# A change to a kernel

A Trainium2 kernel in Tile. Each change is traced through the code before it is run; then its result is given, and at the end why.

## The inputs

The reference program's inputs, by name, type and shape:

~~~text
x: float32 [16, 512, 512]
ctx_768: float32 [16, 120, 384]
g_xattn: float32 [1]
g_ffn: float32 [1]
L0_xattn_Wq: float32 [512, 512]
L0_xattn_bq: float32 [512]
L0_xattn_Wk: float32 [384, 512]
L0_xattn_bk: float32 [512]
L0_xattn_Wv: float32 [384, 512]
L0_xattn_bv: float32 [512]
L0_xattn_Wo: float32 [512, 512]
L0_xattn_bo: float32 [512]
L0_ffn_weight_q: int8 [512, 512]
L0_ffn_weight_scale: float32 [512]
L0_ffn_bias: float32 [512]
~~~

## The kernel

This version passes the check below.

~~~python
from contextlib import ExitStack
import concourse.bass as bass
import concourse.tile as tile
from concourse import mybir, bass_isa
from concourse.masks import make_identity
from concourse._compat import with_exitstack
FP = mybir.dt.float32
HP = mybir.dt.float16
I8 = mybir.dt.int8
I32 = mybir.dt.int32
AF = mybir.ActivationFunctionType
ALU = mybir.AluOpType
AX = mybir.AxisListType
PSUM = bass.MemoryType.PSUM
B, S, D, DC, KV = 16, 512, 512, 384, 120
NS = S // 128
NJ = 4
NG = 4
CQ = D // 128
CK = DC // 128
MAGIC = 12582912.0
PERIOD = 43.0
PBUFS = 4
XBUFS = 4
QSBUFS = 4
XQ_SHARED = False
MSH = 2.0 ** -15
EXPMASK = 0x7F800000
@with_exitstack
def flamingo(ctx, tc, x, y, g_x, g_f, Wq, bq, Wk, bk, Wv, bv, Wo, bo, w8, wsc, fb, out):
    nc = tc.nc
    act, dve, pool, pe, sp = nc.scalar, nc.vector, nc.gpsimd, nc.tensor, nc.sync
    cp = ctx.enter_context(tc.tile_pool(name="const", bufs=1))
    xp = ctx.enter_context(tc.tile_pool(name="xp", bufs=XBUFS))
    fp = ctx.enter_context(tc.tile_pool(name="fp", bufs=2))
    ffp = ctx.enter_context(tc.tile_pool(name="ffp", bufs=4))
    hp = ctx.enter_context(tc.tile_pool(name="hp", bufs=1))
    qsp = ctx.enter_context(tc.tile_pool(name="qsp", bufs=QSBUFS))
    pp = ctx.enter_context(tc.tile_pool(name="pp", bufs=PBUFS))
    op = ctx.enter_context(tc.tile_pool(name="op", bufs=4))
    sm = ctx.enter_context(tc.tile_pool(name="sm", bufs=3))
    ps_s = ctx.enter_context(tc.tile_pool(name="ps_s", bufs=2, space=PSUM))
    ps_o = ctx.enter_context(tc.tile_pool(name="ps_o", bufs=1, space=PSUM))
    ps_g = ctx.enter_context(tc.tile_pool(name="ps_g", bufs=2, space=PSUM))
    x_v = x.rearrange("b (p s) d -> b p s d", s=NS)
    o_v = out.rearrange("b (p s) d -> b p s d", s=NS)
    xt = {}
    def load_x(b):
        xt[b] = xp.tile([128, NS, D], FP, tag="x", name=f"x{b}")
        sp.dma_start(out=xt[b], in_=x_v[b])
    load_x(0)
    wf_q = [pp.tile([128, 2, D], FP, tag="P", name=f"wfq{i}") for i in range(2)]
    for i in range(2):
        act.dma_start(out=wf_q[i], in_=Wq[256 * i : 256 * i + 256, :].rearrange("(c p) n -> p c n", p=128))
    bias3 = cp.tile([128, 3, NJ], FP)
    for i, v in enumerate((bq, bk, bv)):
        act.dma_start(out=bias3[:, i, :], in_=v.rearrange("(j p) -> p j", p=128))
    gates = cp.tile([128, 2], FP)
    act.dma_start(out=gates[:, 0:1], in_=g_x.partition_broadcast(128))
    act.dma_start(out=gates[:, 1:2], in_=g_f.partition_broadcast(128))
    tg = cp.tile([128, 2], FP)
    act.activation(tg, gates, AF.Tanh)
    mhalf = cp.tile([128, NS], FP)
    pool.memset(mhalf, -0.5)
    magic = cp.tile([128, 1], FP)
    pool.memset(magic, MAGIC)
    ident = cp.tile([128, 128], HP)
    make_identity(nc, ident)
    sel = cp.tile([KV, NG, 32], FP)
    pool.memset(sel, 0.0)
    for g in range(NG):
        pool.memset(sel[:, g].rearrange("p (a b) -> p a b", b=NG)[:, :, g : g + 1], 1.0)
    ks = [cp.tile([97, NG, NJ, KV], HP, name=f"ks{i}") for i in range(2)]
    kd = cp.tile([128, NJ, NG, KV], HP)
    pool.memset(kd, 0.0)
    yhl = cp.tile([128, 2, DC], HP)
    for i in range(2):
        pool.memset(ks[i][96:97], -(2.0 ** 15))
    pool.memset(yhl, 0.0)
    stat = cp.tile([128, 8], FP)
    sall = cp.tile([128, 8], FP)
    part = cp.tile([128, 8], FP)
    def amax(dst, src, ax):
        dve.tensor_reduce(dst, src, ax, ALU.max, apply_absolute_value=True)
    for i in range(2):
        amax(part[:, i : i + 1], wf_q[i], AX.XY)
    dve.tensor_tensor(stat[:, 0:1], part[:, 0:1], part[:, 1:2], ALU.max)
    amax(stat[:, 1:2], bias3[:, 0, :], AX.X)
    pool.partition_all_reduce(sall[:, 0:2], stat[:, 0:2], 128, bass_isa.ReduceOp.max)
    def pow2(dst, src):
        dve.tensor_scalar(dst, src, 1e-12, None, ALU.max)
        dve.tensor_single_scalar(dst.bitcast(I32), dst.bitcast(I32), EXPMASK, ALU.bitwise_and)
    tq = cp.tile([128, 1], FP)
    dve.scalar_tensor_tensor(tq, sall[:, 1:2], 1.0 / 512, sall[:, 0:1], ALU.mult, ALU.add)
    p_q = cp.tile([128, 1], FP)
    pow2(p_q, tq)
    s_q = cp.tile([128, 1], FP)
    dve.reciprocal(s_q, p_q)
    dve.tensor_scalar(s_q, s_q, 8.0, None, ALU.mult)
    bq4 = cp.tile([128, NJ], FP)
    dve.tensor_scalar(bq4, bias3[:, 0, :], s_q, 4.0, ALU.mult, ALU.mult)
    w_q = cp.tile([128, 2, CQ, D], HP)
    w_k = cp.tile([128, 2, CK, D], HP)
    w_v = cp.tile([128, 2, CK, D], HP)
    w_o = cp.tile([128, 2, CQ, D], HP)
    def split(wt, c0, n, src, s):
        act.activation(wt[:, 0, c0 : c0 + n, :], src, AF.Copy, scale=s)
        dve.scalar_tensor_tensor(
            wt[:, 1, c0 : c0 + n, :], src, s, wt[:, 0, c0 : c0 + n, :], ALU.mult, ALU.subtract
        )
    for i in range(2):
        split(w_q, 2 * i, 2, wf_q[i], s_q)
    y_f = y.rearrange("b k d -> (b k d)").rearrange("(p f) -> p f", p=128)
    NYF = B * KV * DC // 128
    yp = cp.tile([128, 6], FP)
    for i in range(6):
        yt = qsp.tile([128, NYF // 6], FP, tag="qs", name=f"ys{i}")
        sp.dma_start(out=yt, in_=y_f[:, i * (NYF // 6) : (i + 1) * (NYF // 6)])
        amax(yp[:, i : i + 1], yt, AX.X)
    amax(stat[:, 7:8], yp, AX.X)
    def load_k(w, nm):
        ts = [pp.tile([128, 2, D], FP, tag="P", name=f"wf{nm}{i}") for i in range(2)]
        act.dma_start(out=ts[0], in_=w[0:256, :].rearrange("(c p) n -> p c n", p=128))
        act.dma_start(out=ts[1][:, 0:1, :], in_=w[256:384, :].rearrange("(c p) n -> p c n", p=128))
        return ts
    wf_k = load_k(Wk, "k")
    wf_v = load_k(Wv, "v")
    for i, ts in ((2, wf_k), (4, wf_v)):
        amax(part[:, i : i + 1], ts[0], AX.XY)
        amax(part[:, i + 1 : i + 2], ts[1][:, 0, :], AX.X)
        dve.tensor_tensor(stat[:, i : i + 1], part[:, i : i + 1], part[:, i + 1 : i + 2], ALU.max)
    amax(stat[:, 3:4], bias3[:, 1, :], AX.X)
    amax(stat[:, 5:6], bias3[:, 2, :], AX.X)
    wf_o = [hp.tile([128, 2, D], FP, tag=t, name=f"wfo{i}") for i, t in enumerate(("oh", "ol"))]
    for j in range(NJ):
        for i in range(2):
            act.dma_start(
                out=wf_o[i][32 * j : 32 * j + 32],
                in_=Wo[128 * j + 64 * i : 128 * j + 64 * i + 64, :].rearrange("(g d) n -> d g n", d=32),
            )
    for i in range(2):
        amax(part[:, i : i + 1], wf_o[i], AX.XY)
    dve.tensor_tensor(stat[:, 6:7], part[:, 0:1], part[:, 1:2], ALU.max)
    pool.partition_all_reduce(sall[:, 2:8], stat[:, 2:8], 128, bass_isa.ReduceOp.max)
    pv = cp.tile([128, 6], FP)
    dve.tensor_scalar(pv[:, 0:1], sall[:, 2:3], 1e-12, None, ALU.max)
    dve.tensor_scalar(pv[:, 1:2], sall[:, 4:5], 1e-12, None, ALU.max)
    dve.tensor_scalar(pv[:, 2:4], sall[:, 6:8], 1e-12, None, ALU.max)
    ay = cp.tile([128, 1], FP)
    dve.tensor_scalar(ay, sall[:, 7:8], float(DC), None, ALU.mult)
    dve.scalar_tensor_tensor(pv[:, 4:5], sall[:, 2:3], ay, sall[:, 3:4], ALU.mult, ALU.add)
    dve.scalar_tensor_tensor(pv[:, 5:6], sall[:, 4:5], ay, sall[:, 5:6], ALU.mult, ALU.add)
    pow2(pv, pv)
    iv = cp.tile([128, 6], FP)
    dve.reciprocal(iv, pv)
    s8 = cp.tile([128, 4], FP)
    dve.tensor_scalar(s8, iv[:, 0:4], 8.0, None, ALU.mult)
    s_y = s8[:, 3:4]
    py64 = cp.tile([128, 1], FP)
    dve.tensor_scalar(py64, pv[:, 3:4], 1.0 / 64, None, ALU.mult)
    s_k = cp.tile([128, 1], FP)
    dve.tensor_scalar(s_k, iv[:, 4:5], 2.0 ** 9, None, ALU.mult)
    c_k = cp.tile([128, 1], FP)
    dve.scalar_tensor_tensor(c_k, pv[:, 0:1], py64, s_k, ALU.mult, ALU.mult)
    c_v = cp.tile([128, 1], FP)
    dve.tensor_tensor(c_v, pv[:, 1:2], py64, ALU.mult)
    bks = cp.tile([128, NJ], FP)
    dve.tensor_scalar(bks, bias3[:, 1, :], s_k, None, ALU.mult)
    s_o = cp.tile([128, 1], FP)
    dve.tensor_scalar(s_o, iv[:, 5:6], 2.0 ** 13, None, ALU.mult)
    c_o = cp.tile([128, 1], FP)
    dve.scalar_tensor_tensor(c_o, pv[:, 5:6], 2.0 ** -16, pv[:, 2:3], ALU.mult, ALU.mult)
    dve.tensor_tensor(c_o, c_o, tg[:, 0:1], ALU.mult)
    e_s = cp.tile([128, 1], FP)
    dve.scalar_tensor_tensor(e_s, pv[:, 4:5], (32.0 ** -0.5) / (32.0 * 512.0), p_q, ALU.mult, ALU.mult)
    split(w_k, 0, 2, wf_k[0], s8[:, 0:1])
    split(w_k, 2, 1, wf_k[1][:, 0:1, :], s8[:, 0:1])
    split(w_v, 0, 2, wf_v[0], s8[:, 1:2])
    split(w_v, 2, 1, wf_v[1][:, 0:1, :], s8[:, 1:2])
    for i in range(2):
        split(w_o, 2 * i, 2, wf_o[i], s8[:, 2:3])
    bvb = cp.tile([KV, D], FP)
    act.dma_start(out=bvb, in_=bv.partition_broadcast(KV))
    bob = cp.tile([128, D], FP)
    act.dma_start(out=bob, in_=bo.partition_broadcast(128))
    wsg = cp.tile([128, D], FP)
    act.dma_start(out=wsg, in_=wsc.partition_broadcast(128))
    fbb = cp.tile([128, D], FP)
    act.dma_start(out=fbb, in_=fb.partition_broadcast(128))
    dve.tensor_scalar(bob, bob, tg[:, 0:1], None, ALU.mult)
    dve.tensor_scalar(wsg, wsg, tg[:, 1:2], None, ALU.mult)
    dve.tensor_scalar(fbb, fbb, tg[:, 1:2], None, ALU.mult)
    w8t = pp.tile([128, CQ * D // 4], I32, tag="P", name="w8t")
    act.dma_start(out=w8t.rearrange("p (c n) -> p c n", c=CQ), in_=w8.rearrange("(c p) n -> p c n", p=128))
    w8h = pp.tile([128, CQ * D], HP, tag="P", name="w8h")
    pool.tensor_copy(w8h, w8t.bitcast(I8))
    w_f = cp.tile([128, CQ * CQ, 128], HP)
    sp.dma_start_transpose(w_f, w8h)
    w_fv = w_f.rearrange("p (o i) n -> p i o n", i=CQ)
    plan = []
    base = [0.0]
    def at(t, f, *args):
        plan.append((base[0] + t, len(plan), f, args))
    def rstd_of(mv, tagp):
        ve = sm.tile([128, NS], FP, tag=tagp + "ve", name="ve")
        pool.tensor_scalar(ve, mv[:, :, 1], 1e-5, None, ALU.add)
        r0 = sm.tile([128, NS], FP, tag=tagp + "r0", name="r0")
        pool.tensor_tensor(r0, ve, mhalf, ALU.pow)
        t = sm.tile([128, NS], FP, tag=tagp + "t", name="t")
        pool.tensor_tensor(t, r0, r0, ALU.mult)
        pool.tensor_tensor(t, t, ve, ALU.mult)
        pool.tensor_scalar(t, t, -0.5, 1.5, ALU.mult, ALU.add)
        return r0, t
    xT, V, QS, qhl, OT = {}, {}, {}, {}, {}
    def plan_A(b):
        box = {}
        def stats(s):
            if box.get("st") is None:
                box["st"] = sm.tile([128, NS, 6], FP, tag="st1", name="st1")
                box["mv"] = sm.tile([128, NS, 2], FP, tag="mv1", name="mv1")
            dve.bn_stats(box["st"][:, s, :], xt[b][:, s, :])
            dve.bn_aggr(box["mv"][:, s, :], box["st"][:, s, :])
        def scal1():
            box["rt"] = rstd_of(box["mv"], "a")
        def scal2():
            box["r4"] = sm.tile([128, NS], FP, tag="r4", name="r4")
            dve.scalar_tensor_tensor(box["r4"], box["rt"][0], 4.0, box["rt"][1], ALU.mult, ALU.mult)
        def norm(s):
            box["xf", s] = ffp.tile([128, D], FP, tag="f", name="xf")
            dve.tensor_scalar(
                box["xf", s], xt[b][:, s, :], box["mv"][:, s, 0:1], box["r4"][:, s : s + 1],
                ALU.subtract, ALU.mult,
            )
        def high(s):
            if box.get("xh") is None:
                box["xh"] = hp.tile([128, NS, D], HP, tag="xh", name="xh")
            act.activation(box["xh"][:, s, :], box["xf", s], AF.Copy)
        def low(s):
            if box.get("xl") is None:
                box["xl"] = hp.tile([128, NS, D], HP, tag="xl", name="xl")
            pool.tensor_tensor(box["xl"][:, s, :], box["xf", s], box["xh"][:, s, :], ALU.subtract)
        def addb(s):
            pool.tensor_tensor(xt[b][:, s, :], xt[b][:, s, :], bob, ALU.add)
        def tr(i):
            t = hp.tile([128, NS * CQ, 128], HP, tag=f"xT{i}", name=f"xT{i}")
            sp.dma_start_transpose(t, box[("xh", "xl")[i]].rearrange("p s d -> p (s d)"))
            xT[b, i] = t.rearrange("d (s c) p -> d c s p", c=CQ)
        if b:
            at(-60, load_x, b)
        for s in range(NS):
            at(-40 + 0.7 * s, stats, s)
        at(-37, scal1)
        at(-35.6, scal2)
        for s in range(NS):
            at(-35.4 + 1.6 * s, norm, s)
            at(-34.9 + 1.6 * s, high, s)
            at(-34.3 + 1.6 * s, low, s)
            at(-9 + 1.25 * s, addb, s)
        at(-28.9, tr, 0)
        at(-27.2, tr, 1)
    def plan_K(b):
        i = b % 2
        box = {}
        def ld():
            box["y"] = hp.tile([KV, DC], FP, tag="y", name="yt")
            sp.dma_start(out=box["y"], in_=y[b])
        def yhigh():
            act.activation(yhl[0:KV, 0, :], box["y"], AF.Copy, scale=s_y[0:KV])
        def ylow():
            dve.scalar_tensor_tensor(
                yhl[0:KV, 1, :], box["y"], s_y[0:KV], yhl[0:KV, 0, :], ALU.mult, ALU.subtract
            )
        def tr():
            box["yT"] = hp.tile([128, 2, CK, 128], HP, tag="yT", name="yT")
            sp.dma_start_transpose(
                box["yT"].rearrange("d h c p -> d (h c) p"), yhl.rearrange("p h d -> p (h d)")
            )
        def kproj():
            yT = box["yT"]
            pk = ps_g.tile([128, NJ, KV], FP, tag="g", name="pk")
            for j in range(NJ):
                n = 0
                for c in range(CK):
                    for (wi, yi) in ((0, 0), (0, 1), (1, 0)):
                        pe.matmul(
                            pk[:, j, :], w_k[:, wi, c, 128 * j : 128 * j + 128], yT[:, yi, c, 0:KV],
                            start=n == 0, stop=n == 3 * CK - 1,
                        )
                        n += 1
            box["pk"] = pk
        def kfull():
            box["kf"] = hp.tile([128, NJ, KV], FP, tag="kf", name="kf")
            dve.scalar_tensor_tensor(
                box["kf"], box["pk"], c_k, bks.unsqueeze(2).to_broadcast([128, NJ, KV]),
                ALU.mult, ALU.add,
            )
        def khigh():
            box["kh"] = hp.tile([128, NJ, KV], HP, tag="kh", name="kh")
            act.activation(box["kh"], box["kf"], AF.Copy)
        def klow():
            box["kl"] = hp.tile([128, NJ, KV], HP, tag="kl", name="kl")
            pool.tensor_tensor(box["kl"], box["kf"], box["kh"], ALU.subtract)
        def dkd(g):
            r = slice(32 * g, 32 * g + 32)
            sp.dma_start(out=kd[r, :, g, :], in_=box["kh"][r])
        def dks(g):
            r = slice(32 * g, 32 * g + 32)
            sp.dma_start(out=ks[i][0:32, g], in_=box["kh"][r])
            sp.dma_start(out=ks[i][32:64, g], in_=box["kh"][r])
            sp.dma_start(out=ks[i][64:96, g], in_=box["kl"][r])
        def vproj():
            yT = box["yT"]
            box["pv"] = pvv = ps_g.tile([KV, D], FP, tag="g", name="pvv")
            n = 0
            for c in range(CK):
                for (yi, wi) in ((0, 0), (0, 1), (1, 0)):
                    pe.matmul(
                        pvv, yT[:, yi, c, 0:KV], w_v[:, wi, c, :], start=n == 0, stop=n == 3 * CK - 1
                    )
                    n += 1
        def vfull():
            V[b] = fp.tile([KV, D], FP, tag="V", name="V")
            dve.scalar_tensor_tensor(V[b], box["pv"], c_v[0:KV], bvb, ALU.mult, ALU.add)
        at(-66, ld)
        at(-50, yhigh)
        at(-49.3, ylow)
        at(-48.5, tr)
        at(-40.5, kproj)
        at(-38.3, kfull)
        at(-37.6, khigh)
        at(-37, klow)
        for g in range(NG):
            at(-36.9 + 0.7 * g, dkd, g)
            at(-26 + 2 * g, dks, g)
        at(-7.0, vproj)
        at(-5.0, vfull)
    def plan_Q(b):
        box = {}
        def proj(j):
            box["p", j] = pq = ps_g.tile([128, S], FP, tag="g", name="pq")
            n = 0
            for c in range(CQ):
                for (wi, xi) in ((0, 0), (0, 1), (1, 0)):
                    pe.matmul(
                        pq.rearrange("p (s t) -> p s t", t=128),
                        w_q[:, wi, c, 128 * j : 128 * j + 128], xT[b, xi][:, c],
                        start=n == 0, stop=n == 3 * CQ - 1,
                    )
                    n += 1
        def high(j):
            if qhl.get(b) is None:
                qhl[b] = fp.tile([128, NJ, S], HP, tag="qh", name="qh")
            act.activation(qhl[b][:, j, :], box["p", j], AF.Identity, bias=bq4[:, j : j + 1])
        def low(j):
            if box.get("ql") is None:
                box["ql"] = hp.tile([128, NJ, S], HP, tag="xl", name="ql")
            dve.scalar_tensor_tensor(
                box["ql"][:, j, :], box["p", j], bq4[:, j : j + 1], qhl[b][:, j, :],
                ALU.add, ALU.subtract,
            )
        def stack(g):
            t = qsp.tile([97, NJ, S], HP, tag="qs", name=f"qs{b}_{g}")
            QS[b, g] = t
            r = slice(32 * g, 32 * g + 32)
            sp.dma_start(out=t[0:32], in_=qhl[b][r])
            sp.dma_start(out=t[32:64], in_=box["ql"][r])
            sp.dma_start(out=t[64:96], in_=qhl[b][r])
        def mx(j, s, n):
            if n == 2:
                pm = ps_s.tile([128, 2, 512], FP, tag="s", name="pm")
            else:
                pm = ps_g.tile([128, 1, 512], FP, tag="g", name="pm")
            box["m", j, s] = pm
            for k in range(n):
                pe.matmul(pm[:, k, 0 : NG * KV], qhl[b][:, j, 128 * (s + k) : 128 * (s + k) + 128],
                          kd[:, j], start=True, stop=True)
        def red(j, s, n):
            if box.get("M") is None:
                box["M"] = sm.tile([128, NS, NG, NJ], FP, tag="M", name="M")
            pm = box["m", j, s][:, :, 0 : NG * KV].rearrange("p s (g k) -> p s g k", k=KV)
            dve.tensor_reduce(box["M"][:, s : s + n, :, j], pm, AX.X, ALU.max)
        def mh():
            box["Mh"] = sm.tile([128, NS, NG * NJ], HP, tag="Mh", name="Mh")
            dve.tensor_scalar(box["Mh"], box["M"].rearrange("p s g j -> p s (g j)"), MSH, None, ALU.mult)
        def mt():
            box["pmt"] = pmt = ps_g.tile([16, S], FP, tag="g", name="pmt")
            for s in range(NS):
                pe.matmul(pmt[:, 128 * s : 128 * s + 128], box["Mh"][:, s, :], ident, start=True, stop=True)
        def me():
            box["mT"] = hp.tile([16, S], HP, tag="mT", name="mT")
            act.activation(box["mT"], box["pmt"], AF.Copy)
        def row(g):
            sp.dma_start(out=QS[b, g][96:97], in_=box["mT"][4 * g : 4 * g + 4, :])
        for j in range(NJ):
            t = -24.6 + 2.7 * j
            at(t, proj, j)
            at(t + 2.7, high, j)
            at(t + 3.3, low, j)
            n = 2 if j < 2 else 1
            for s in range(0, NS, n):
                at(-21 + 1.05 * (NS * j + s), mx, j, s, n)
                at(-20.65 + 1.05 * (NS * j + s), red, j, s, n)
        for g in range(NG):
            at(-13 + 2 * g, stack, g)
            at(-3.2 + 0.66 * g, row, g)
        at(-4.4, mh)
        at(-4.2, mt)
        at(-3.8, me)
    def plan_D(b):
        i = b % 2
        box = {}
        P = {}
        def sc(g, h):
            box["s", g, h] = pss = ps_s.tile([KV, 2, S], FP, tag="s", name="pss")
            for k in range(2):
                j = 2 * h + k
                pe.matmul(pss[:, k, :], ks[i][:, g, j, :], QS[b, g][:, j, :], start=True, stop=True)
        def ex(g, h):
            P[g, h] = pp.tile([KV, 2, S], FP, tag="P", name="P")
            act.activation(P[g, h], box["s", g, h], AF.Exp, scale=e_s[0:KV])
        def av(g):
            if box.get("den") is None:
                box["den"] = ps_o.tile([128, S], FP, tag="den", name="den")
            box["o"] = po = ps_o.tile([128, S], FP, tag="o", name="po")
            for j in range(NJ):
                r = slice(32 * j, 32 * j + 32)
                pe.matmul(po[r], V[b][:, 128 * j + 32 * g : 128 * j + 32 * g + 32],
                          P[g, j // 2][:, j % 2, :], start=True, stop=True, tile_position=(0, 32 * j))
            for j in range(NJ):
                r = slice(32 * j, 32 * j + 32)
                pe.matmul(box["den"][r], sel[:, g, :], P[g, j // 2][:, j % 2, :],
                          start=g == 0, stop=g == NG - 1, tile_position=(0, 32 * j))
        def ev(g):
            box["u", g] = op.tile([128, S], FP, tag="ou", name="ou")
            act.activation(box["u", g], box["o"], AF.Copy, scale=s_o)
        def rec():
            box["rc"] = hp.tile([128, S], FP, tag="rc", name="rc")
            dve.reciprocal(box["rc"], box["den"])
        def shuf(g):
            box["R", g] = ffp.tile([128, D], FP, tag="f", name="R")
            dve.stream_shuffle(box["R", g], box["rc"], [g] * 32)
        def mul(g):
            pool.tensor_tensor(box["u", g], box["u", g], box["R", g], ALU.mult)
        def high(g):
            if OT.get((b, 0)) is None:
                OT[b, 0] = hp.tile([128, NG, S], HP, tag="oh", name="oh")
            act.activation(OT[b, 0][:, g, :], box["u", g], AF.Copy)
        def low(g):
            if OT.get((b, 1)) is None:
                OT[b, 1] = hp.tile([128, NG, S], HP, tag="ol", name="ol")
            pool.tensor_tensor(OT[b, 1][:, g, :], box["u", g], OT[b, 0][:, g, :], ALU.subtract)
        for g in range(NG):
            for h in range(2):
                t = 1.5 + 2.05 * (2 * g + h)
                at(t, sc, g, h)
                at(t + 0.6, ex, g, h)
            at(t + 1.5, av, g)
            at(t + 3.5, ev, g)
            at(22.4 + 0.65 * g, shuf, g)
            tm = (23.0, 24.1, 26.4, 28.7)[g]
            at(tm, mul, g)
            at(tm + 1.3, high, g)
            at((25.3, 27.6, 29.9, 31.0)[g], low, g)
        at(19, rec)
    def plan_W(b):
        box = {}
        def wo(p, g):
            if g == 0:
                box["w", p] = ps_s.tile([128, 2, D], FP, tag="s", name="pw")
            for k in range(2):
                s = 2 * p + k
                for n, (oi, wi) in enumerate(((0, 0), (0, 1), (1, 0))):
                    pe.matmul(box["w", p][:, k, :], OT[b, oi][:, g, 128 * s : 128 * s + 128],
                              w_o[:, wi, g, :], start=g == 0 and n == 0, stop=g == NG - 1 and n == 2)
        def res(p):
            x1 = xt[b][:, 2 * p : 2 * p + 2, :]
            dve.scalar_tensor_tensor(x1, box["w", p], c_o, x1, ALU.mult, ALU.add)
        def st2(s):
            if box.get("st") is None:
                for k, n in (("st", 6), ("mv", 2)):
                    box[k] = sm.tile([128, NS, n], FP, tag=k + "2", name=k)
                for k in ("am", "nm"):
                    box[k] = sm.tile([128, NS], FP, tag=k, name=k)
            dve.bn_stats(box["st"][:, s, :], xt[b][:, s, :])
            dve.bn_aggr(box["mv"][:, s, :], box["st"][:, s, :])
        def neg(s):
            pool.tensor_scalar(box["nm"][:, s : s + 1], box["mv"][:, s, 0:1], -1.0, None, ALU.mult)
        def cen(s):
            if box.get("xc") is None:
                box["xc"] = hp.tile([128, NS, D], FP, tag="xc", name="xc")
            act.activation(box["xc"][:, s, :], xt[b][:, s, :], AF.Identity, bias=box["nm"][:, s : s + 1])
        def mxa(s):
            amax(box["am"][:, s : s + 1], box["xc"][:, s, :], AX.X)
        def addb(s):
            pool.tensor_tensor(xt[b][:, s, :], xt[b][:, s, :], fbb, ALU.add)
        def scal1():
            r0, t = rstd_of(box["mv"], "w")
            box["r"] = sm.tile([128, NS], FP, tag="r2", name="r2")
            pool.tensor_tensor(box["r"], r0, t, ALU.mult)
        def scal2():
            a = sm.tile([128, NS], FP, tag="a2", name="a2")
            dve.tensor_tensor(a, box["am"], box["r"], ALU.mult)
            dve.tensor_scalar(a, a, 1e-6, None, ALU.max)
            box["a"] = a
            ra = sm.tile([128, NS], FP, tag="ra", name="ra")
            dve.reciprocal(ra, a)
            box["qs"] = sm.tile([128, NS], FP, tag="qsc", name="qsc")
            dve.scalar_tensor_tensor(box["qs"], ra, 127.0, box["r"], ALU.mult, ALU.mult)
        def scal3():
            box["xs"] = sm.tile([128, NS], FP, tag="xs", name="xs")
            pool.tensor_scalar(box["xs"], box["a"], 1.0 / 127.0, None, ALU.mult)
        def quant(s):
            xc = box["xc"]
            act.activation(xc[:, s, :], xc[:, s, :], AF.Identity, bias=magic, scale=box["qs"][:, s : s + 1])
        def integ(s):
            if box.get("q") is None:
                box["q"] = hp.tile([128, NS, D], HP, tag="xT0" if XQ_SHARED else "xq", name="xq")
            dve.tensor_scalar(box["q"][:, s, :], box["xc"][:, s, :], MAGIC, None, ALU.subtract)
        def tr():
            box["T"] = hp.tile([128, NS * CQ, 128], HP, tag="xqT", name="xqT")
            sp.dma_start_transpose(box["T"], box["q"].rearrange("p s d -> p (s d)"))
        def ffn(s):
            box["f", s] = pf = ps_g.tile([128, D], FP, tag="g", name="pf")
            for c in range(CQ):
                pe.matmul(pf.rearrange("p (o n) -> p o n", n=128), box["T"][:, s * CQ + c, :],
                          w_fv[:, c], start=c == 0, stop=c == CQ - 1)
        def deq(s):
            box["t", s] = ffp.tile([128, D], FP, tag="f", name="t")
            dve.scalar_tensor_tensor(
                box["t", s], box["f", s], box["xs"][:, s : s + 1], wsg, ALU.mult, ALU.mult
            )
        def fin(s):
            pool.tensor_tensor(xt[b][:, s, :], xt[b][:, s, :], box["t", s], ALU.add)
        def store():
            sp.dma_start(out=o_v[b], in_=xt[b])
        for p in range(2):
            for g in range(NG):
                at(29 + 5.6 * p + 1.4 * g, wo, p, g)
            at(36 + 6.8 * p, res, p)
        for s in range(NS):
            t = 37.3 + 6.8 * (s // 2) + 0.7 * (s % 2)
            at(t, st2, s)
            at(t + 0.9, neg, s)
            at(t + 1.2, cen, s)
            at(t + 2.0, mxa, s)
            at(48.5 + 1.25 * s, addb, s)
            at(48.4 + 0.72 * s, quant, s)
            at(49.2 + 0.72 * s, integ, s)
            at(56.5 + 1.7 * s, ffn, s)
            at(57.5 + 1.7 * s, deq, s)
            at(58.3 + 1.7 * s, fin, s)
        at(46.0, scal1)
        at(47.6, scal2)
        at(48.2, scal3)
        at(52.2, tr)
        at(66, store)
    for b in range(B):
        base[0] = PERIOD * b
        for p in (plan_A, plan_K, plan_Q, plan_D, plan_W):
            p(b)
    for _, _, f, args in sorted(plan, key=lambda p: p[:2]):
        f(*args)
_INS = [
    "x", "ctx_768", "g_xattn", "g_ffn", "L0_xattn_Wq", "L0_xattn_bq", "L0_xattn_Wk", "L0_xattn_bk",
    "L0_xattn_Wv", "L0_xattn_bv", "L0_xattn_Wo", "L0_xattn_bo", "L0_ffn_weight_q",
    "L0_ffn_weight_scale", "L0_ffn_bias",
]
def build(nc, args):
    with tile.TileContext(nc) as tc, tc.manual_schedule():
        flamingo(tc, *args)
def kernel(**inputs):
    import numpy as _np
    import concourse.bacc as _bacc
    from concourse.bass_utils import run_bass_kernel_spmd as _run
    nc = _bacc.Bacc("TRN2", target_bir_lowering=False, num_devices=1)
    arrays, args = {}, []
    for name in _INS:
        a = _np.ascontiguousarray(inputs[name])
        if a.dtype.itemsize == 1:
            a = a.view(_np.int32)
        arrays[f"in_{name}_dram"] = a
        args.append(
            nc.dram_tensor(f"in_{name}_dram", a.shape, mybir.dt.from_np(a.dtype), kind="ExternalInput").ap()
        )
    args.append(nc.dram_tensor("out_0_dram", (B, S, D), FP, kind="ExternalOutput").ap())
    build(nc, args)
    r = _run(nc, [arrays], core_ids=[0])
    return r.results[0]["out_0_dram"]
~~~

## The check

Each version is built for the chip and then run in the instruction-level simulator with its race detector on. The run must end, and the outputs must be finite and agree with the reference within bounds. A version can fail by a data race, a semaphore race, a deadlock, NaN or inf, wrong values, a read of memory that it has not written, or a refusal by the build. The simulator fills memory that was never written with NaN and refuses most reads of bytes that still belong to an earlier tile. Tile gives a tile its slot at its first write; tiles of one tag take their slots in the order in which the code first writes them, while other ready work may be reordered; a deadlock over slots is found when the kernel is built.

## Change 1, to the kernel above

~~~diff
--- before.py
+++ after.py
@@ -45,162 +45,218 @@
     x_v = x.rearrange("b (p s) d -> b p s d", s=NS)
     o_v = out.rearrange("b (p s) d -> b p s d", s=NS)
     xt = {}
-    def load_x(b):
-        xt[b] = xp.tile([128, NS, D], FP, tag="x", name=f"x{b}")
-        sp.dma_start(out=xt[b], in_=x_v[b])
-    load_x(0)
-    wf_q = [pp.tile([128, 2, D], FP, tag="P", name=f"wfq{i}") for i in range(2)]
-    for i in range(2):
-        act.dma_start(out=wf_q[i], in_=Wq[256 * i : 256 * i + 256, :].rearrange("(c p) n -> p c n", p=128))
+    plan = []
+    base = [0.0]
+    def at(t, f, *args):
+        plan.append((base[0] + t, len(plan), f, args))
     bias3 = cp.tile([128, 3, NJ], FP)
-    for i, v in enumerate((bq, bk, bv)):
-        act.dma_start(out=bias3[:, i, :], in_=v.rearrange("(j p) -> p j", p=128))
     gates = cp.tile([128, 2], FP)
-    act.dma_start(out=gates[:, 0:1], in_=g_x.partition_broadcast(128))
-    act.dma_start(out=gates[:, 1:2], in_=g_f.partition_broadcast(128))
     tg = cp.tile([128, 2], FP)
-    act.activation(tg, gates, AF.Tanh)
     mhalf = cp.tile([128, NS], FP)
-    pool.memset(mhalf, -0.5)
     magic = cp.tile([128, 1], FP)
-    pool.memset(magic, MAGIC)
     ident = cp.tile([128, 128], HP)
-    make_identity(nc, ident)
     sel = cp.tile([KV, NG, 32], FP)
-    pool.memset(sel, 0.0)
-    for g in range(NG):
-        pool.memset(sel[:, g].rearrange("p (a b) -> p a b", b=NG)[:, :, g : g + 1], 1.0)
     ks = [cp.tile([97, NG, NJ, KV], HP, name=f"ks{i}") for i in range(2)]
     kd = cp.tile([128, NJ, NG, KV], HP)
-    pool.memset(kd, 0.0)
     yhl = cp.tile([128, 2, DC], HP)
-    for i in range(2):
-        pool.memset(ks[i][96:97], -(2.0 ** 15))
-    pool.memset(yhl, 0.0)
+    part = cp.tile([128, 16], FP)
     stat = cp.tile([128, 8], FP)
     sall = cp.tile([128, 8], FP)
-    part = cp.tile([128, 8], FP)
-    def amax(dst, src, ax):
-        dve.tensor_reduce(dst, src, ax, ALU.max, apply_absolute_value=True)
-    for i in range(2):
-        amax(part[:, i : i + 1], wf_q[i], AX.XY)
-    dve.tensor_tensor(stat[:, 0:1], part[:, 0:1], part[:, 1:2], ALU.max)
-    amax(stat[:, 1:2], bias3[:, 0, :], AX.X)
-    pool.partition_all_reduce(sall[:, 0:2], stat[:, 0:2], 128, bass_isa.ReduceOp.max)
-    def pow2(dst, src):
-        dve.tensor_scalar(dst, src, 1e-12, None, ALU.max)
-        dve.tensor_single_scalar(dst.bitcast(I32), dst.bitcast(I32), EXPMASK, ALU.bitwise_and)
-    tq = cp.tile([128, 1], FP)
-    dve.scalar_tensor_tensor(tq, sall[:, 1:2], 1.0 / 512, sall[:, 0:1], ALU.mult, ALU.add)
     p_q = cp.tile([128, 1], FP)
-    pow2(p_q, tq)
     s_q = cp.tile([128, 1], FP)
-    dve.reciprocal(s_q, p_q)
-    dve.tensor_scalar(s_q, s_q, 8.0, None, ALU.mult)
     bq4 = cp.tile([128, NJ], FP)
-    dve.tensor_scalar(bq4, bias3[:, 0, :], s_q, 4.0, ALU.mult, ALU.mult)
+    pv = cp.tile([128, 6], FP)
+    iv = cp.tile([128, 6], FP)
+    s8 = cp.tile([128, 4], FP)
+    ay = cp.tile([128, 1], FP)
+    py64 = cp.tile([128, 1], FP)
+    s_k = cp.tile([128, 1], FP)
+    c_k = cp.tile([128, 1], FP)
+    c_v = cp.tile([128, 1], FP)
+    bks = cp.tile([128, NJ], FP)
+    s_o = cp.tile([128, 1], FP)
+    c_o = cp.tile([128, 1], FP)
+    e_s = cp.tile([128, 1], FP)
     w_q = cp.tile([128, 2, CQ, D], HP)
     w_k = cp.tile([128, 2, CK, D], HP)
     w_v = cp.tile([128, 2, CK, D], HP)
     w_o = cp.tile([128, 2, CQ, D], HP)
-    def split(wt, c0, n, src, s):
-        act.activation(wt[:, 0, c0 : c0 + n, :], src, AF.Copy, scale=s)
-        dve.scalar_tensor_tensor(
-            wt[:, 1, c0 : c0 + n, :], src, s, wt[:, 0, c0 : c0 + n, :], ALU.mult, ALU.subtract
-        )
-    for i in range(2):
-        split(w_q, 2 * i, 2, wf_q[i], s_q)
-    y_f = y.rearrange("b k d -> (b k d)").rearrange("(p f) -> p f", p=128)
-    NYF = B * KV * DC // 128
-    yp = cp.tile([128, 6], FP)
-    for i in range(6):
-        yt = qsp.tile([128, NYF // 6], FP, tag="qs", name=f"ys{i}")
-        sp.dma_start(out=yt, in_=y_f[:, i * (NYF // 6) : (i + 1) * (NYF // 6)])
-        amax(yp[:, i : i + 1], yt, AX.X)
-    amax(stat[:, 7:8], yp, AX.X)
-    def load_k(w, nm):
-        ts = [pp.tile([128, 2, D], FP, tag="P", name=f"wf{nm}{i}") for i in range(2)]
-        act.dma_start(out=ts[0], in_=w[0:256, :].rearrange("(c p) n -> p c n", p=128))
-        act.dma_start(out=ts[1][:, 0:1, :], in_=w[256:384, :].rearrange("(c p) n -> p c n", p=128))
-        return ts
-    wf_k = load_k(Wk, "k")
-    wf_v = load_k(Wv, "v")
-    for i, ts in ((2, wf_k), (4, wf_v)):
-        amax(part[:, i : i + 1], ts[0], AX.XY)
-        amax(part[:, i + 1 : i + 2], ts[1][:, 0, :], AX.X)
-        dve.tensor_tensor(stat[:, i : i + 1], part[:, i : i + 1], part[:, i + 1 : i + 2], ALU.max)
-    amax(stat[:, 3:4], bias3[:, 1, :], AX.X)
-    amax(stat[:, 5:6], bias3[:, 2, :], AX.X)
-    wf_o = [hp.tile([128, 2, D], FP, tag=t, name=f"wfo{i}") for i, t in enumerate(("oh", "ol"))]
-    for j in range(NJ):
+    w_f = cp.tile([128, CQ * CQ, 128], HP)
+    w_fv = w_f.rearrange("p (o i) n -> p i o n", i=CQ)
+    bvb = cp.tile([KV, D], FP)
+    bob = cp.tile([128, D], FP)
+    wsg = cp.tile([128, D], FP)
+    fbb = cp.tile([128, D], FP)
+    s_y = s8[:, 3:4]
+    def load_x(b):
+        xt[b] = xp.tile([128, NS, D], FP, tag="x", name=f"x{b}")
+        sp.dma_start(out=xt[b], in_=x_v[b])
+    def amax(dst, src, ax):
+        dve.tensor_reduce(dst, src, ax, ALU.max, apply_absolute_value=True)
+    def pow2(dst, src):
+        dve.tensor_scalar(dst, src, 1e-12, None, ALU.max)
+        dve.tensor_single_scalar(dst.bitcast(I32), dst.bitcast(I32), EXPMASK, ALU.bitwise_and)
+    def plan_S():
+        wf = {}
+        y_f = y.rearrange("b k d -> (b k d)").rearrange("(p f) -> p f", p=128)
+        NYF = B * KV * DC // 128 // 6
+        src = {"q": Wq, "k": Wk, "v": Wv}
+        dst = {"q": w_q, "k": w_k, "v": w_v, "o": w_o}
+        nch = {"q": CQ, "k": CK, "v": CK, "o": CQ}
+        scl = {"q": s_q, "k": s8[:, 0:1], "v": s8[:, 1:2], "o": s8[:, 2:3]}
+        col = {"q": 0, "k": 2, "v": 4, "o": 6}
+        def consts():
+            pool.memset(mhalf, -0.5)
+            pool.memset(magic, MAGIC)
+            make_identity(nc, ident)
+            pool.memset(sel, 0.0)
+            for g in range(NG):
+                pool.memset(sel[:, g].rearrange("p (a b) -> p a b", b=NG)[:, :, g : g + 1], 1.0)
+            pool.memset(yhl, 0.0)
+            pool.memset(kd, 0.0)
+        def krow(i):
+            pool.memset(ks[i][96:97], -(2.0 ** 15))
+        def ld(w, i):
+            n = min(2, nch[w] - 2 * i)
+            if w == "o":
+                wf[w, i] = hp.tile([128, 2, D], FP, tag=("oh", "ol")[i], name=f"wf{w}{i}")
+                for j in range(NJ):
+                    act.dma_start(
+                        out=wf[w, i][32 * j : 32 * j + 32],
+                        in_=Wo[128 * j + 64 * i : 128 * j + 64 * i + 64, :].rearrange("(g d) n -> d g n", d=32),
+                    )
+            else:
+                wf[w, i] = pp.tile([128, 2, D], FP, tag="P", name=f"wf{w}{i}")
+                act.dma_start(
+                    out=wf[w, i][:, 0:n, :],
+                    in_=src[w][256 * i : 256 * i + 128 * n, :].rearrange("(c p) n -> p c n", p=128),
+                )
+        def mx(w, i):
+            n = min(2, nch[w] - 2 * i)
+            amax(part[:, col[w] + i : col[w] + i + 1], wf[w, i][:, 0:n, :], AX.XY)
+        def hi(w, i):
+            n = min(2, nch[w] - 2 * i)
+            act.activation(dst[w][:, 0, 2 * i : 2 * i + n, :], wf[w, i][:, 0:n, :], AF.Copy, scale=scl[w])
+        def lo(w, i):
+            n = min(2, nch[w] - 2 * i)
+            dve.scalar_tensor_tensor(
+                dst[w][:, 1, 2 * i : 2 * i + n, :], wf[w, i][:, 0:n, :], scl[w],
+                dst[w][:, 0, 2 * i : 2 * i + n, :], ALU.mult, ALU.subtract,
+            )
+        def ldb():
+            for i, v in enumerate((bq, bk, bv)):
+                act.dma_start(out=bias3[:, i, :], in_=v.rearrange("(j p) -> p j", p=128))
+        def ldg():
+            act.dma_start(out=gates[:, 0:1], in_=g_x.partition_broadcast(128))
+            act.dma_start(out=gates[:, 1:2], in_=g_f.partition_broadcast(128))
+        def ldrow(dst, v, n):
+            act.dma_start(out=dst, in_=v.partition_broadcast(n))
+        def gate():
+            act.activation(tg, gates, AF.Tanh)
+        def statq():
+            amax(stat[:, 1:2], bias3[:, 0, :], AX.X)
+            dve.tensor_tensor(stat[:, 0:1], part[:, 0:1], part[:, 1:2], ALU.max)
+        def allq():
+            pool.partition_all_reduce(sall[:, 0:2], stat[:, 0:2], 128, bass_isa.ReduceOp.max)
+        def scaleq():
+            dve.scalar_tensor_tensor(p_q, sall[:, 1:2], 1.0 / 512, sall[:, 0:1], ALU.mult, ALU.add)
+            pow2(p_q, p_q)
+            dve.reciprocal(s_q, p_q)
+            dve.tensor_scalar(s_q, s_q, 8.0, None, ALU.mult)
+            dve.tensor_scalar(bq4, bias3[:, 0, :], s_q, 4.0, ALU.mult, ALU.mult)
+        def ldy(i):
+            wf["y", i] = qsp.tile([128, NYF], FP, tag="qs", name=f"ys{i}")
+            sp.dma_start(out=wf["y", i], in_=y_f[:, i * NYF : (i + 1) * NYF])
+        def mxy(i):
+            amax(part[:, 10 + i : 11 + i], wf["y", i], AX.X)
+        def stats():
+            amax(stat[:, 3:4], bias3[:, 1, :], AX.X)
+            amax(stat[:, 5:6], bias3[:, 2, :], AX.X)
+            for w in "kvo":
+                c = col[w]
+                dve.tensor_tensor(stat[:, c : c + 1], part[:, c : c + 1], part[:, c + 1 : c + 2], ALU.max)
+            amax(stat[:, 7:8], part[:, 10:16], AX.X)
+        def alls():
+            pool.partition_all_reduce(sall[:, 2:8], stat[:, 2:8], 128, bass_isa.ReduceOp.max)
+        def scales():
+            dve.tensor_scalar(ay, sall[:, 7:8], float(DC), None, ALU.mult)
+            dve.tensor_copy(pv[:, 0:1], sall[:, 2:3])
+            dve.tensor_copy(pv[:, 1:2], sall[:, 4:5])
+            dve.tensor_copy(pv[:, 2:4], sall[:, 6:8])
+            dve.scalar_tensor_tensor(pv[:, 4:5], sall[:, 2:3], ay, sall[:, 3:4], ALU.mult, ALU.add)
+            dve.scalar_tensor_tensor(pv[:, 5:6], sall[:, 4:5], ay, sall[:, 5:6], ALU.mult, ALU.add)
+            pow2(pv, pv)
+            dve.reciprocal(iv, pv)
+            dve.tensor_scalar(s8, iv[:, 0:4], 8.0, None, ALU.mult)
+            dve.tensor_scalar(py64, pv[:, 3:4], 1.0 / 64, None, ALU.mult)
+            dve.tensor_scalar(s_k, iv[:, 4:5], 2.0 ** 9, None, ALU.mult)
+            dve.scalar_tensor_tensor(c_k, pv[:, 0:1], py64, s_k, ALU.mult, ALU.mult)
+            dve.tensor_scalar(bks, bias3[:, 1, :], s_k, None, ALU.mult)
+        def scales2():
+            dve.tensor_tensor(c_v, pv[:, 1:2], py64, ALU.mult)
+            dve.tensor_scalar(s_o, iv[:, 5:6], 2.0 ** 13, None, ALU.mult)
+            dve.scalar_tensor_tensor(
+                e_s, pv[:, 4:5], (32.0 ** -0.5) / (32.0 * 512.0), p_q, ALU.mult, ALU.mult
+            )
+            dve.scalar_tensor_tensor(c_o, pv[:, 5:6], 2.0 ** -16, pv[:, 2:3], ALU.mult, ALU.mult)
+            dve.tensor_tensor(c_o, c_o, tg[:, 0:1], ALU.mult)
+        def gated(dst, i):
+            dve.tensor_scalar(dst, dst, tg[:, i : i + 1], None, ALU.mult)
+        def ldf():
+            wf["f"] = pp.tile([128, CQ * D // 4], I32, tag="P", name="w8t")
+            act.dma_start(
+                out=wf["f"].rearrange("p (c n) -> p c n", c=CQ), in_=w8.rearrange("(c p) n -> p c n", p=128)
+            )
+        def castf():
+            wf["h"] = pp.tile([128, CQ * D], HP, tag="P", name="w8h")
+            pool.tensor_copy(wf["h"], wf["f"].bitcast(I8))
+        def trf():
+            sp.dma_start_transpose(w_f, wf["h"])
+        t = -60
+        at(t, load_x, 0)
+        at(t, ld, "q", 0)
+        at(t + 0.7, ld, "q", 1)
+        at(t + 0.7, consts)
+        at(t + 1.3, ldb)
+        at(t + 3, ldg)
+        at(t + 4, gate)
+        for i in range(6):
+            at(t + 1 + 1.7 * i, ldy, i)
+            at(t + 11 + 1.7 * i, mxy, i)
         for i in range(2):
-            act.dma_start(
-                out=wf_o[i][32 * j : 32 * j + 32],
-                in_=Wo[128 * j + 64 * i : 128 * j + 64 * i + 64, :].rearrange("(g d) n -> d g n", d=32),
-            )
-    for i in range(2):
-        amax(part[:, i : i + 1], wf_o[i], AX.XY)
-    dve.tensor_tensor(stat[:, 6:7], part[:, 0:1], part[:, 1:2], ALU.max)
-    pool.partition_all_reduce(sall[:, 2:8], stat[:, 2:8], 128, bass_isa.ReduceOp.max)
-    pv = cp.tile([128, 6], FP)
-    dve.tensor_scalar(pv[:, 0:1], sall[:, 2:3], 1e-12, None, ALU.max)
-    dve.tensor_scalar(pv[:, 1:2], sall[:, 4:5], 1e-12, None, ALU.max)
-    dve.tensor_scalar(pv[:, 2:4], sall[:, 6:8], 1e-12, None, ALU.max)
-    ay = cp.tile([128, 1], FP)
-    dve.tensor_scalar(ay, sall[:, 7:8], float(DC), None, ALU.mult)
-    dve.scalar_tensor_tensor(pv[:, 4:5], sall[:, 2:3], ay, sall[:, 3:4], ALU.mult, ALU.add)
-    dve.scalar_tensor_tensor(pv[:, 5:6], sall[:, 4:5], ay, sall[:, 5:6], ALU.mult, ALU.add)
-    pow2(pv, pv)
-    iv = cp.tile([128, 6], FP)
-    dve.reciprocal(iv, pv)
-    s8 = cp.tile([128, 4], FP)
-    dve.tensor_scalar(s8, iv[:, 0:4], 8.0, None, ALU.mult)
-    s_y = s8[:, 3:4]
-    py64 = cp.tile([128, 1], FP)
-    dve.tensor_scalar(py64, pv[:, 3:4], 1.0 / 64, None, ALU.mult)
-    s_k = cp.tile([128, 1], FP)
-    dve.tensor_scalar(s_k, iv[:, 4:5], 2.0 ** 9, None, ALU.mult)
-    c_k = cp.tile([128, 1], FP)
-    dve.scalar_tensor_tensor(c_k, pv[:, 0:1], py64, s_k, ALU.mult, ALU.mult)
-    c_v = cp.tile([128, 1], FP)
-    dve.tensor_tensor(c_v, pv[:, 1:2], py64, ALU.mult)
-    bks = cp.tile([128, NJ], FP)
-    dve.tensor_scalar(bks, bias3[:, 1, :], s_k, None, ALU.mult)
-    s_o = cp.tile([128, 1], FP)
-    dve.tensor_scalar(s_o, iv[:, 5:6], 2.0 ** 13, None, ALU.mult)
-    c_o = cp.tile([128, 1], FP)
-    dve.scalar_tensor_tensor(c_o, pv[:, 5:6], 2.0 ** -16, pv[:, 2:3], ALU.mult, ALU.mult)
-    dve.tensor_tensor(c_o, c_o, tg[:, 0:1], ALU.mult)
-    e_s = cp.tile([128, 1], FP)
-    dve.scalar_tensor_tensor(e_s, pv[:, 4:5], (32.0 ** -0.5) / (32.0 * 512.0), p_q, ALU.mult, ALU.mult)
-    split(w_k, 0, 2, wf_k[0], s8[:, 0:1])
-    split(w_k, 2, 1, wf_k[1][:, 0:1, :], s8[:, 0:1])
-    split(w_v, 0, 2, wf_v[0], s8[:, 1:2])
-    split(w_v, 2, 1, wf_v[1][:, 0:1, :], s8[:, 1:2])
-    for i in range(2):
-        split(w_o, 2 * i, 2, wf_o[i], s8[:, 2:3])
-    bvb = cp.tile([KV, D], FP)
-    act.dma_start(out=bvb, in_=bv.partition_broadcast(KV))
-    bob = cp.tile([128, D], FP)
-    act.dma_start(out=bob, in_=bo.partition_broadcast(128))
-    wsg = cp.tile([128, D], FP)
-    act.dma_start(out=wsg, in_=wsc.partition_broadcast(128))
-    fbb = cp.tile([128, D], FP)
-    act.dma_start(out=fbb, in_=fb.partition_broadcast(128))
-    dve.tensor_scalar(bob, bob, tg[:, 0:1], None, ALU.mult)
-    dve.tensor_scalar(wsg, wsg, tg[:, 1:2], None, ALU.mult)
-    dve.tensor_scalar(fbb, fbb, tg[:, 1:2], None, ALU.mult)
-    w8t = pp.tile([128, CQ * D // 4], I32, tag="P", name="w8t")
-    act.dma_start(out=w8t.rearrange("p (c n) -> p c n", c=CQ), in_=w8.rearrange("(c p) n -> p c n", p=128))
-    w8h = pp.tile([128, CQ * D], HP, tag="P", name="w8h")
-    pool.tensor_copy(w8h, w8t.bitcast(I8))
-    w_f = cp.tile([128, CQ * CQ, 128], HP)
-    sp.dma_start_transpose(w_f, w8h)
-    w_fv = w_f.rearrange("p (o i) n -> p i o n", i=CQ)
-    plan = []
-    base = [0.0]
-    def at(t, f, *args):
-        plan.append((base[0] + t, len(plan), f, args))
+            at(t + 4.5 + i, ld, "k", i)
+            at(t + 7.5 + i, mx, "q", i)
+            at(t + 14.1 + i, hi, "q", i)
+            at(t + 15.2 + i, lo, "q", i)
+            at(t + 17.5 + 1.2 * i, mx, "k", i)
+            at(t + 16.5 + i, ld, "v", i)
+            at(t + 21.4 + 1.2 * i, mx, "v", i)
+            at(t + 17.7 + i, ld, "o", i)
+            at(t + 23.5 + 1.2 * i, mx, "o", i)
+            at(t + 30 + i, hi, "k", i)
+            at(t + 30.8 + i, lo, "k", i)
+            at(t + 34 + i, hi, "v", i)
+            at(t + 34.8 + i, lo, "v", i)
+            at(t + 40 + i, hi, "o", i)
+            at(t + 40.8 + i, lo, "o", i)
+            at(t + 6 + 2 * i, krow, i)
+        at(t + 10, statq)
+        at(t + 10.5, allq)
+        at(t + 12, scaleq)
+        at(t + 25.5, stats)
+        at(t + 26.5, alls)
+        at(t + 27.5, scales)
+        at(t + 31.5, scales2)
+        at(t + 20, ldrow, bvb, bv, KV)
+        at(t + 20.7, ldrow, bob, bo, 128)
+        at(t + 21.4, ldrow, wsg, wsc, 128)
+        at(t + 22, ldrow, fbb, fb, 128)
+        at(t + 36, gated, bob, 0)
+        at(t + 37, gated, wsg, 1)
+        at(t + 38, gated, fbb, 1)
+        at(t + 35, ldf)
+        at(t + 42, castf)
+        at(t + 50, trf)
     def rstd_of(mv, tagp):
         ve = sm.tile([128, NS], FP, tag=tagp + "ve", name="ve")
         pool.tensor_scalar(ve, mv[:, :, 1], 1e-5, None, ALU.add)
@@ -554,6 +610,7 @@
         at(48.2, scal3)
         at(52.2, tr)
         at(66, store)
+    plan_S()
     for b in range(B):
         base[0] = PERIOD * b
         for p in (plan_A, plan_K, plan_Q, plan_D, plan_W):
~~~

### Trace

1. The diff, in order.
- Hunk 1a: `plan`, `base`, `at` move ahead of setup. All const tiles are declared first, in `cp` (bufs=1). `part` grows to [128, 16]; `tq` and `yp` go.
- Hunk 1b: setup work becomes closures of `plan_S`, placed with `at` from `t = -60`. It touches tag "P" (4 slots), tag "qs" (4 slots), tags "oh"/"ol" (1 each), and tag "x".
- Hunk 1c: the 1e-12 clamps on `pv` parts become `tensor_copy`, with the clamp left to `pow2(pv, pv)`. `scales2` takes c_v, s_o, e_s, c_o.
- Hunk 2: `plan_S()` is called once before the loop over b, with `base[0]` still 0.0.

2. Order of issue. The last lines run `sorted(plan, key=lambda p: p[:2])`, so closures are traced by (time, insertion index). Before the change every setup instruction was traced ahead of any plan entry. Now setup entries at -60 to -10 interleave with those of b=0, whose base is also 0.0. No line shifts b=0 later. Each const tile therefore needs its writer's time set against its earliest reader's.

3. Q weights. `ld q0` at -60, `ld q1` at -59.3, `mx q` at -52.5 and -51.5, `statq` at -50, `allq` at -49.5, `scaleq` at -48, `hi q` at -45.9 and -44.9, `lo q` at -44.8 and -43.8. The first matmul reader of w_q is `proj(0)` at -24.6, and the first reader of bq4 is `high(0)` at -21.9. Both writers are traced earlier, so this path closes.

4. Indices of `part`. q uses columns 0,1; k 2,3; v 4,5; o 6,7; y 10..15. `stats` reads 2..7 and 10:16; columns 8,9 are never read. `mx o` ends at -35.3 and the last `mxy` is at -40.5, both before `stats` at -34.5. For k and v with i=1, n = min(2, 3-2) = 1, and `wf[w, i][:, 0:n, :]` reads only the chunk that was loaded. All written before use.

5. Clamps. `pow2` starts with `dve.tensor_scalar(dst, src, 1e-12, None, ALU.max)` over all six columns of pv, so reciprocal never meets zero. Removing `tq` makes `pow2(p_q, p_q)` in place over one element per partition; the mask was already in place. Values keep.

6. Slots of "P". First writes: q0 -60, q1 -59.3, k0 -55.5, k1 -54.5, then v0 -43.5, v1 -42.5. v0 needs q0, whose last reader `lo q0` is at -44.8; v1 needs q1, last read at -43.8. `ldf` at -25 takes k0's slot, last read at -29.2; `castf` at -18 takes k1's, last read at -28.2. The first `ex` at 2.1 takes v0's, last read at -25.2. No cycle over this tag.

7. Slots of "qs". `ldy(4)` is at -59 + 6.8 = -52.2, but ys0's reader `mxy(0)` is at -49. SP must therefore hold ldy(4) until DVE does mxy(0); likewise ldy(5) at -50.5 waits for mxy(1) at -47.3. Can DVE wait on something behind ldy(4) in SP's queue? Ahead of mxy(1) on DVE stand mx q, statq, `ylow` of batch 0 at -49.3, scaleq and mxy(0). Their inputs from other engines come from act's DMAs, Pool, `ld` of y at -66, `ldy(0)` at -59 and act's `yhigh`; none sits behind ldy(4) on SP. The wait resolves. The "qs" stacks at -13 come long after the last mxy at -40.5.

8. That list brought up `yhigh` and `ylow` of batch 0, which read a setup scale. Who writes it? `yhigh` is `act.activation(yhl[0:KV, 0, :], box["y"], AF.Copy, scale=s_y[0:KV])` at -50. `s_y = s8[:, 3:4]` is a view of s8. The only write of s8 is `dve.tensor_scalar(s8, iv[:, 0:4], 8.0, None, ALU.mult)` in `scales`, at t + 27.5 = -32.5. Its inputs exist no sooner: `alls` is at -33.5 and `stats` at -34.5. The read is traced 17.5 units ahead of the write.

9. Could a dependency still put the write first? Dependencies follow the accesses in traced order. A read traced at -50 ahead of any write has no producer to wait on; the later write can only be ordered behind the read. Reordering of ready work may not move a write above a prior read of the same bytes. s8 is also a tile that has had no first write, so it has no slot at that point. Its [128, 4] bytes are unwritten at every batch-0 read before -32.5. No memset touches s8: `consts` covers mhalf, magic, ident, sel, yhl and kd. The read is real on every schedule.

10. The rest of batch 0's K path. `ylow` at -49.3 reads s_y likewise. `kproj` at -40.5 reads w_k, written by `hi k` at -30 and -29 and `lo k` at -29.2 and -28.2. `kfull` at -38.3 reads c_k and bks, written at -32.5. So w_k, c_k and bks are also read ahead of their first write, later than s8. From b=1 on the base is 43, so yhigh falls at -7 and these reads would be served.

11. Other readers. `vproj` at -7 follows `hi v`/`lo v` (-26 to -24.2); `vfull` at -5 follows c_v (-28.5) and bvb (-40). `addb` at -9 follows `gated bob` at -24. mhalf is set at -59.3 and read by scal1 at -37. kd's memset at -59.3 precedes dkd at -36.9. krow(0) and krow(1) at -54 and -52 precede `sc` at 1.5. ident is read at -4.2. w_f comes at -10, ffn at 56.5. wf o is last read at -18.2, before "oh" is rewritten at 24.3. `tg` at -56 follows gates at -57. All of these hold.

12. New operands. `pool.memset`, the DVE `tensor_copy` calls and `partition_all_reduce` work on SBUF tiles only, so the rule that GpSimd has no access to PSUM is not touched. In the const pool only `part` grows, by 8 columns, while `tq` and `yp` go.

13. Weighing. One fault class stands: tiles of setup are read by batch 0's K chain before any write. The earliest is `yhigh` at -50 with scale `s_y`, 17.5 units ahead of `scales`. It is certain on every schedule and met before any NaN could reach the outputs, either as a tile without its first write or as bytes never written. A deadlock over "qs" was ruled out in step 7. The forecast is a failure as a read of memory that was never written, with NaN on the way as the weaker alternative.

Verdict before the run: it reads memory that it has not written, or goes out of bounds (chance of passing: 3 in 100).

### Result

The version read memory that it had not written, or went out of bounds.

~~~text
RuntimeError: Attempt to read data for sbuf tensor w_k_123 (id: 36) accessed memory that's uninitialized
~~~

## Trying a fix

Steps 8 to 10 found this fault. The message names w_k, step 10's case: `kproj` at -40.5 against `hi k` from -30. That it precedes s8 likely comes from the separate weight load, which needs no yT. Setup must end sooner; one earlier origin in `plan_S` serves all these readers.

~~~diff
--- before.py
+++ after.py
@@ -213,5 +213,5 @@
         def trf():
             sp.dma_start_transpose(w_f, wf["h"])
-        t = -60
+        t = -80
         at(t, load_x, 0)
         at(t, ld, "q", 0)
~~~

With the origin at -80, `scales` falls at -52.5, before `yhigh` at -50, and `lo k` ends at -48.2, before `kproj` at -40.5. Setup keeps its inner order, so the slot wait of `ldy(4)` and `ldy(5)` stays, and is over by -67.3, before batch 0's first entry at -66. No tile is added. The remaining risk is a fault in the rewritten setup that the early stop hid, such as a race or a wrong scale. Chance of passing: 88 in 100.

The patched version passed the check.

The run confirms that `t = -80` clears the read of unwritten memory and that the build accepts the shifted slot waits; the patched version was not run on a chip. The patch cures the fault, and interleaves less of setup with batch 0 in the traced order. Moving the base of every batch later by the same amount would give the same order; moving batch 0's alone would also change its order against batch 1. Why the message came ahead of any on `s8` remains the try's untested guess.

## Why change 1 failed

The deciding rule, that a read has a producer to wait on only in a write traced before it, comes from the language's tracking of accesses in traced order. Before the change, the `split` calls and the scale arithmetic ran before any plan entry, so program order protected these reads. A chip would be harmed: by the code, batch 0 would use leftover bytes as K weights and scales (not run).

The trace in hindsight. The forecast was right. Steps 8 and 10 decided it, the first for the scale and the second for the named tile. Step 13 ranks `yhigh` as the earliest, yet the message names the K weights. The result of `kproj` depends on `yhigh` through `yhl` and `yT`, but that read was not the one reported; why is not shown. The result settles that the build accepts a read issued before a tile's first write, at least for `w_k`. The slot arguments of steps 6 and 7 fit the patched version, where all setup times shift by 20. Its pass also fits the order now being right for `s8`, `c_k` and `bks`.

To carry over. When straight-line setup is turned into timed closures sorted together with the main plan, compare each setup tile's write time with its earliest batch-0 read, per-partition scales included.
